# A change to a kernel

A Trainium2 kernel in Tile. Each change is traced through the code before it is run; then its result is given, and at the end why.

## The reference

~~~python
import numpy as np
import jax
import jax.numpy as jnp
def _softmax(x, axis=-1):
    return jax.nn.softmax(x, axis=axis)
def _gelu(x):
    return jax.nn.gelu(x, approximate=True)
def _silu(x):
    return jax.nn.silu(x)
def _sigmoid(x):
    return jax.nn.sigmoid(x)
def _layernorm(x, axis=-1, eps=1e-05):
    m = jnp.mean(x, axis=axis, keepdims=True)
    v = jnp.var(x, axis=axis, keepdims=True)
    return (x - m) / jnp.sqrt(v + eps)
def _scatter_add(tgt, idx, src, axis=0):
    return tgt.at[idx].add(src)
def _segment_sum(src, seg, n):
    return jax.ops.segment_sum(src, seg, n)
kernel_name = 'mk_recurrent_d1_jaxref_r4_19e06c'
def setup_inputs(seed: int=0):
    np.random.seed(seed)
    _w = jnp.asarray
    def _L0_attn_setup():
        import jax, jax.numpy as jnp
        import numpy as np
        EMBED_DIM = 256
        NUM_HEADS = 16
        CONTEXT = 250
        MAX_PERIOD = 10000.0
        HEAD_DIM = EMBED_DIM // NUM_HEADS
        def _apply_rope(q, k):
            B, H, T, D = q.shape
            ds = jnp.arange(D // 2, dtype=jnp.float32)
            freqs = jnp.exp(ds * (-np.log(MAX_PERIOD) * 2.0 / D))
            ts = jnp.arange(T, dtype=jnp.float32)
            ang = ts[:, None] * freqs[None, :]
            cos = jnp.cos(ang)
            sin = jnp.sin(ang)
            def rot(x):
                xr = x.reshape(B, H, T, D // 2, 2)
                xa, xb = (xr[..., 0], xr[..., 1])
                ya = xa * cos - xb * sin
                yb = xa * sin + xb * cos
                return jnp.stack([ya, yb], axis=-1).reshape(B, H, T, D)
            return (rot(q), rot(k))
        key = jax.random.key(seed)
        k1, k2, k3 = jax.random.split(key, 3)
        B, T = (2, 512)
        query = jax.random.normal(k1, (B, T, EMBED_DIM), jnp.float32)
        in_proj_w = jax.random.normal(k2, (3 * EMBED_DIM, EMBED_DIM), jnp.float32) * EMBED_DIM ** (-0.5)
        out_proj_w = jax.random.normal(k3, (EMBED_DIM, EMBED_DIM), jnp.float32) * EMBED_DIM ** (-0.5)
        return {'query': query, 'in_proj_w': in_proj_w, 'out_proj_w': out_proj_w}
    _L0_attn_in = _L0_attn_setup()
    def _L0_ffn_setup():
        import jax, jax.numpy as jnp
        import numpy as np
        import math
        D_IN = 256
        FEATURES = (1024, 1024, 256)
        BATCH, SEQ = (8, 512)
        def _conn_dense(kernel_bool, x):
            w = jnp.where(kernel_bool, jnp.float32(1.0), jnp.float32(-1.0))
            return x @ w
        key = jax.random.key(seed)
        kx, kk0, kk1, kk2 = jax.random.split(key, 4)
        x = jax.random.normal(kx, (BATCH, SEQ, D_IN), dtype=jnp.float32)
        k0 = jax.random.randint(kk0, (2 * D_IN, FEATURES[0]), 0, 2).astype(jnp.bool_)
        k1 = jax.random.randint(kk1, (FEATURES[0], FEATURES[1]), 0, 2).astype(jnp.bool_)
        k2 = jax.random.randint(kk2, (FEATURES[1], FEATURES[2]), 0, 2).astype(jnp.bool_)
        s0 = jnp.asarray(1.0 / math.sqrt(2 * D_IN), dtype=jnp.float32)
        s1 = jnp.asarray(1.0 / math.sqrt(FEATURES[0]), dtype=jnp.float32)
        s2 = jnp.asarray(1.0 / math.sqrt(FEATURES[1]), dtype=jnp.float32)
        return {'x': x, 'k0': k0, 'k1': k1, 'k2': k2, 's0': s0, 's1': s1, 's2': s2}
    _L0_ffn_in = _L0_ffn_setup()
    _d = {'L0_attn_query': _L0_attn_in['query'], 'L0_attn_in_proj_w': _L0_attn_in['in_proj_w'], 'L0_attn_out_proj_w': _L0_attn_in['out_proj_w'], 'L0_ffn_k0': _L0_ffn_in['k0'], 'L0_ffn_k1': _L0_ffn_in['k1'], 'L0_ffn_k2': _L0_ffn_in['k2'], 'L0_ffn_s0': _L0_ffn_in['s0'], 'L0_ffn_s1': _L0_ffn_in['s1'], 'L0_ffn_s2': _L0_ffn_in['s2']}
    _x0 = _d['L0_attn_query']
    _d['L0_attn_query'] = jax.random.normal(jax.random.fold_in(jax.random.key(seed), 1), (8, 512, 256), dtype=_x0.dtype)
    del _x0
    return _d
def reference(L0_attn_query, L0_attn_in_proj_w, L0_attn_out_proj_w, L0_ffn_k0, L0_ffn_k1, L0_ffn_k2, L0_ffn_s0, L0_ffn_s1, L0_ffn_s2):
    def _L0_attn_ref(query, in_proj_w, out_proj_w):
        import jax, jax.numpy as jnp
        import numpy as np
        EMBED_DIM = 256
        NUM_HEADS = 16
        CONTEXT = 250
        MAX_PERIOD = 10000.0
        HEAD_DIM = EMBED_DIM // NUM_HEADS
        def _apply_rope(q, k):
            B, H, T, D = q.shape
            ds = jnp.arange(D // 2, dtype=jnp.float32)
            freqs = jnp.exp(ds * (-np.log(MAX_PERIOD) * 2.0 / D))
            ts = jnp.arange(T, dtype=jnp.float32)
            ang = ts[:, None] * freqs[None, :]
            cos = jnp.cos(ang)
            sin = jnp.sin(ang)
            def rot(x):
                xr = x.reshape(B, H, T, D // 2, 2)
                xa, xb = (xr[..., 0], xr[..., 1])
                ya = xa * cos - xb * sin
                yb = xa * sin + xb * cos
                return jnp.stack([ya, yb], axis=-1).reshape(B, H, T, D)
            return (rot(q), rot(k))
        B, T, E = query.shape
        H, D = (NUM_HEADS, HEAD_DIM)
        proj = query @ in_proj_w.T
        qkv = proj.reshape(B, T, 3, H, D)
        q = jnp.transpose(qkv[:, :, 0], (0, 2, 1, 3))
        k = jnp.transpose(qkv[:, :, 1], (0, 2, 1, 3))
        v = jnp.transpose(qkv[:, :, 2], (0, 2, 1, 3))
        q, k = _apply_rope(q, k)
        pos = jnp.arange(T)
        delta = pos[:, None] - pos[None, :]
        mask = (delta >= 0) & (delta < CONTEXT)
        scores = jnp.einsum('bhtd,bhsd->bhts', q, k) * D ** (-0.5)
        scores = jnp.where(mask[None, None, :, :], scores, jnp.finfo(scores.dtype).min)
        attn = jax.nn.softmax(scores, axis=-1)
        x = jnp.einsum('bhts,bhsd->bhtd', attn, v)
        x = jnp.transpose(x, (0, 2, 1, 3)).reshape(B, T, E)
        return x @ out_proj_w.T
    def _L0_ffn_ref(x, k0, k1, k2, s0, s1, s2):
        import jax, jax.numpy as jnp
        import numpy as np
        import math
        D_IN = 256
        FEATURES = (1024, 1024, 256)
        BATCH, SEQ = (8, 512)
        def _conn_dense(kernel_bool, x):
            w = jnp.where(kernel_bool, jnp.float32(1.0), jnp.float32(-1.0))
            return x @ w
        h = jnp.concatenate([x, -x], axis=-1)
        h = s0 * _conn_dense(k0, h)
        h = jax.nn.relu(h) * 2
        h = s1 * _conn_dense(k1, h)
        h = jax.nn.relu(h) * 2
        h = s2 * _conn_dense(k2, h)
        return h
    x = L0_attn_query
    xn = _layernorm(x, axis=-1)
    s = _L0_attn_ref(xn, L0_attn_in_proj_w, L0_attn_out_proj_w)
    g = _silu(_L0_ffn_ref(xn, L0_ffn_k0, L0_ffn_k1, L0_ffn_k2, L0_ffn_s0, L0_ffn_s1, L0_ffn_s2))
    x = x + s * g
    return x
~~~

## The kernel

This version passes the check below.

~~~python
import heapq
import itertools
from contextlib import ExitStack
import concourse.bass as bass
import concourse.tile as tile
from concourse import mybir
from concourse.bass import ds, ts
from concourse.masks import make_identity
from concourse._compat import with_exitstack
F32 = mybir.dt.float32
F32R = mybir.dt.float32r
U8 = mybir.dt.uint8
AF = mybir.ActivationFunctionType
ALU = mybir.AluOpType
HEADS = 16
CONTEXT = 250
MAX_PERIOD = 10000.0
EPS = 1e-5
MASKED = -1e30
LEAST, MOST = 1e-20, 1e30
@with_exitstack
def tile_attention_times_gated_ffn(
    ctx: ExitStack,
    tc: tile.TileContext,
    x: bass.AP,
    w_qkv: bass.AP,
    w_o: bass.AP,
    k0: bass.AP,
    k1: bass.AP,
    k2: bass.AP,
    s: bass.AP,
    rope: bass.AP,
    out: bass.AP,
):
    nc = tc.nc
    P = 128
    B, T, E = x.shape
    H = HEADS
    D = E // H
    NT = T // P
    EC = E // P
    F0, F1 = k0.shape[1], k1.shape[1]
    NF0, NF1 = F0 // P, F1 // P
    SEEN = (CONTEXT + P) // 2 * 2
    WIN = 3 * P
    NG = H // 4
    assert CONTEXT <= 2 * P and D == 16 and EC == 2 and NT == 4 and NG == 4
    const = ctx.enter_context(tc.tile_pool(name="const", bufs=1))
    xpool = ctx.enter_context(tc.tile_pool(name="xpool", bufs=3))
    one = ctx.enter_context(tc.tile_pool(name="one", bufs=1))
    stacks = ctx.enter_context(tc.tile_pool(name="stacks", bufs=2))
    turned = ctx.enter_context(tc.tile_pool(name="turned", bufs=1))
    work = ctx.enter_context(tc.tile_pool(name="work", bufs=2))
    small = ctx.enter_context(tc.tile_pool(name="small", bufs=4))
    hpool = ctx.enter_context(tc.tile_pool(name="hpool", bufs=1))
    dram = ctx.enter_context(tc.tile_pool(name="dram", bufs=2, space=bass.MemoryType.DRAM))
    PSUM = bass.MemoryType.PSUM
    ps_s = ctx.enter_context(tc.tile_pool(name="ps_s", bufs=2, space=PSUM))
    ps_o = ctx.enter_context(tc.tile_pool(name="ps_o", bufs=1, space=PSUM))
    ps_m = ctx.enter_context(tc.tile_pool(name="ps_m", bufs=3, space=PSUM))
    xs = {}
    def load_x(b, t):
        xs[b, t] = xpool.tile([P, E], F32, tag=f"x{t}", name=f"x_{b}_{t}")
        nc.sync.dma_start(xs[b, t], x[b, ts(t, P), :])
    raw = ctx.enter_context(ExitStack())
    raw_pool = raw.enter_context(tc.tile_pool(name="raw", bufs=1))
    s_sb = const.tile([P, 3], F32, name="s_sb")
    wqkv_sb = const.tile([P, EC, 3 * E], F32, name="wqkv_sb")
    wo_sb = const.tile([P, EC, E], F32, name="wo_sb")
    rope_sb = const.tile([P, 2, T], F32, name="rope_sb")
    kb0 = raw_pool.tile([P, 2 * EC, F0], U8, name="kb0")
    kb1 = raw_pool.tile([P, NF0, F1], U8, name="kb1")
    kb2 = raw_pool.tile([P, NF1, E], U8, name="kb2")
    nc.scalar.dma_start(s_sb, s.partition_broadcast(P))
    nc.scalar.dma_start(kb0, k0.rearrange("(c p) f -> p c f", p=P))
    for t in range(NT):
        load_x(0, t)
    nc.scalar.dma_start(wqkv_sb, w_qkv.rearrange("(c p) f -> p c f", p=P))
    nc.sync.dma_start(rope_sb, rope.rearrange("i p t -> p i t"))
    nc.sync.dma_start(kb1, k1.rearrange("(c p) f -> p c f", p=P))
    nc.sync.dma_start(kb2, k2.rearrange("(c p) f -> p c f", p=P))
    nc.sync.dma_start(wo_sb, w_o.rearrange("(c p) f -> p c f", p=P))
    ident = const.tile([P, P], F32, name="ident")
    make_identity(nc, ident)
    ones = const.tile([P, 1], F32, name="ones")
    nc.gpsimd.memset(ones, 1.0)
    minus_half = const.tile([P, NT], F32, name="minus_half")
    nc.gpsimd.memset(minus_half, -0.5)
    v_pads = []
    for i in range(2):
        vp = const.tile([P, NT, H * (D + 1) + D], F32, name=f"v_pad{i}")
        nc.gpsimd.memset(vp, 1.0)
        v_pads.append(vp)
    counts = const.tile([P, B], F32, name="counts")
    w0_sb = const.tile([P, EC, F0], F32R, name="w0_sb")
    w1_sb = const.tile([P, NF0, F1], F32R, name="w1_sb")
    w2_sb = const.tile([P, NF1, E], F32R, name="w2_sb")
    sgn = const.tile([P, 3], F32, name="sgn")
    sgn2 = const.tile([P, 3], F32, name="sgn2")
    sgnn = const.tile([P, 3], F32, name="sgnn")
    scales = const.tile([P, 2], F32, name="scales")
    def signs():
        nc.vector.tensor_scalar(sgn2, s_sb, 0.0, None, ALU.is_gt)
        nc.vector.tensor_scalar(sgnn, s_sb, 0.0, None, ALU.is_lt)
        nc.vector.tensor_tensor(sgn, sgn2, sgnn, ALU.subtract)
        nc.vector.tensor_scalar(sgn2, sgn, 2.0, None, ALU.mult)
        nc.vector.tensor_scalar(sgnn, sgn, -1.0, None, ALU.mult)
    def make_w0(c):
        nc.vector.tensor_tensor(w0_sb[:, c], kb0[:, c], kb0[:, EC + c], ALU.subtract)
    def make_w1(c, engine):
        if engine is nc.scalar:
            nc.scalar.activation(
                w1_sb[:, c], kb1[:, c], AF.Identity, bias=sgnn[:, 1:2], scale=sgn2[:, 1:2]
            )
        else:
            engine.tensor_scalar(
                w1_sb[:, c], kb1[:, c], sgn2[:, 1:2], sgnn[:, 1:2], ALU.mult, ALU.add
            )
    def make_w2():
        nc.gpsimd.tensor_scalar(w2_sb, kb2, 2.0, -1.0, ALU.mult, ALU.add)
        mag = small.tile([P, 3], F32, tag="mag", name="mag")
        nc.vector.tensor_tensor(mag, s_sb, sgn, ALU.mult)
        nc.vector.tensor_scalar(
            mag[:, 0:1], mag[:, 0:1], 8.0, mag[:, 1:2], ALU.mult, ALU.mult
        )
        nc.vector.tensor_tensor(scales[:, 0:1], mag[:, 0:1], s_sb[:, 2:3], ALU.mult)
        nc.vector.tensor_scalar(scales[:, 1:2], scales[:, 0:1], -1.0, None, ALU.mult)
    SEQ = 42.0
    L1, L2, L3 = 0.87, 3.45, 1.87
    states = {}
    def run(pieces):
        clock, count_, due = 0.0, itertools.count(), []
        def follow(at, more):
            for delay, f in more if isinstance(more, list) else ():
                heapq.heappush(due, (at + delay, next(count_), f))
        for _, cost, f in sorted(pieces, key=lambda piece: piece[0]):
            while due and due[0][0] <= clock:
                at, _, g = heapq.heappop(due)
                follow(at, g())
            more = f()
            clock += cost
            follow(clock, more)
        while due:
            at, _, g = heapq.heappop(due)
            follow(at, g())
    def stats(b):
        st = states[b] = {"v": v_pads[b % 2]}
        mv = small.tile([P, NT, 2], F32, tag="mv", name=f"mv_{b}")
        rstd = small.tile([P, NT], F32, tag="rstd", name=f"rstd_{b}")
        for t in range(NT):
            bn = small.tile([P, 6], F32, tag="bn", name=f"bn_{b}_{t}")
            nc.vector.bn_stats(bn, xs[b, t])
            nc.vector.bn_aggr(mv[:, t, :], bn)
        nc.vector.tensor_scalar(rstd, mv[:, :, 1], EPS, None, ALU.add)
        nc.gpsimd.tensor_tensor(rstd, rstd, minus_half, ALU.pow)
        st["mv"], st["rstd"] = mv, rstd
    def norm(b, t):
        st = states[b]
        xn = st["xn", t] = work.tile([P, E], F32, tag="xn", name=f"xn_{b}_{t}")
        nc.vector.tensor_scalar(
            xn, xs[b, t], st["mv"][:, t, 0:1], st["rstd"][:, t : t + 1],
            ALU.subtract, ALU.mult,
        )
    def turn_x(b, t):
        st = states[b]
        xn = st.pop(("xn", t))
        if t == 0:
            st["xT"] = one.tile([P, EC, T], F32, tag="xT", name=f"xT_{b}")
            for p in "hl":
                st["x" + p] = one.tile([P, EC, T], F32R, tag="x" + p, name=f"x{p}_{b}")
        pt = ps_m.tile([P, EC, P], F32, tag="mm", name=f"xnT_ps_{b}_{t}")
        for c in range(EC):
            nc.tensor.transpose(pt[:, c, :], xn[:, ts(c, P)], ident)
        hi, lo = (st["x" + p][:, :, ts(t, P)] for p in "hl")
        def parts_():
            nc.scalar.mul(hi, pt, sgn[:, 0:1])
            nc.vector.tensor_copy(st["xT"][:, :, ts(t, P)], pt)
        def low():
            nc.vector.scalar_tensor_tensor(
                lo, pt, sgn[:, 0:1], hi.bitcast(F32), ALU.mult, ALU.subtract
            )
        return [(0.0, parts_), (0.5, low)]
    def project_v(b, t):
        st = states[b]
        v = ps_m.tile([P, H, D], F32, tag="mm", name=f"v_ps_{b}_{t}")
        for c in range(EC):
            nc.tensor.matmul(
                v.rearrange("p h d -> p (h d)"),
                st["xT"][:, c, ts(t, P)],
                wqkv_sb[:, c, 2 * E :],
                start=(c == 0),
                stop=(c == EC - 1),
            )
        vs = st["v"][:, t, : H * (D + 1)].rearrange("p (h d) -> p h d", d=D + 1)
        return [(0.0, lambda: nc.scalar.copy(vs[:, :, 0:D], v))]
    def project(b, what, part):
        st = states[b]
        col = E * "qk".index(what) + P * "ab".index(part)
        ps = ps_m.tile([P, T], F32, tag="mm", name=f"{what}{part}_ps_{b}")
        for c in range(EC):
            nc.tensor.matmul(
                ps, wqkv_sb[:, c, ds(col, P)], st["xT"][:, c, :],
                start=(c == 0), stop=(c == EC - 1),
            )
        m = turned.tile(
            [P, 2, T], F32, tag=f"m{part}", name=f"m_{what}{part}_{b}",
            bufs=2 if part == "a" else 1,
        )
        st[what, part] = m
        def times(i):
            nc.vector.tensor_tensor(
                m[:, i], ps, rope_sb[:, i if part == "a" else 1 - i], ALU.mult
            )
        def both():
            times(0)
            times(1)
            if part == "b":
                return [
                    (1.4, lambda: rotate(b, what)),
                    (4.0, lambda: split_hi(b, what)),
                    (5.1, lambda: split_lo(b, what)),
                ]
        return [(0.0, both)]
    def rotate(b, what):
        st = states[b]
        m, n = st[what, "a"], st.pop((what, "b"))
        for i, op in enumerate((ALU.subtract, ALU.add)):
            nc.gpsimd.tensor_tensor(m[:, i], m[:, i], n[:, i], op)
    def to_dram(b, what, part, tile_):
        st = states[b]
        for turn in range(2 if what == "q" else 1):
            if part == 0:
                st["dram", what, turn] = dram.tile(
                    [P, 4, T], F32, tag=f"{what}{turn}", name=f"d{what}{turn}_{b}"
                )
            nc.sync.dma_start(
                st["dram", what, turn][:, ds(2 * (part ^ turn), 2), :], tile_.bitcast(F32)
            )
    def split_hi(b, what):
        st = states[b]
        hi = st["hi"] = turned.tile([P, 2, T], F32R, tag="hi", name=f"{what}h_{b}")
        nc.scalar.copy(hi, st[what, "a"])
        to_dram(b, what, 0, hi)
    def split_lo(b, what):
        st = states[b]
        m = st.pop((what, "a"))
        lo = m.bitcast(F32R)
        nc.vector.tensor_tensor(lo, m, st["hi"].bitcast(F32), ALU.subtract)
        to_dram(b, what, 1, lo)
    def stack(b, g):
        st = states[b]
        for what in ("k0", "q0", "q1"):
            t = stacks.tile([P, T], F32R, tag=what, name=f"{what}_{b}_{g}")
            rows = st["dram", what[0], int(what[1])][32 * g : 32 * g + 32]
            nc.sync.dma_start(t.bitcast(F32), rows.rearrange("p n t -> (p n) t"))
            st[what, g] = t
    def prepare(b):
        if b == 0:
            at = dict(stats=-40, norm=-38, x=-36, k=0, q=3, v=9)
            dx, dp, dv = 1.0, 1.5, 1.5
        else:
            at = dict(stats=9, norm=13.5, x=15, k=21, q=24, v=28)
            dx, dp, dv = 1.3, 1.5, 1.6
            at = {n: SEQ * (b - 1) + f for n, f in at.items()}
        out = [(at["stats"], 0, lambda: stats(b))]
        for t in range(NT):
            out += [
                (at["norm"] + dx * t, 0, lambda t=t: norm(b, t)),
                (at["x"] + dx * t, 0.25, lambda t=t: turn_x(b, t)),
                (at["v"] + dv * t, 0.87, lambda t=t: project_v(b, t)),
            ]
        for what in "kq":
            out += [
                (at[what], 1.75, lambda w=what: project(b, w, "a")),
                (at[what] + dp, 1.75, lambda w=what: project(b, w, "b")),
            ]
        return out
    def layer(b, name, src, w, f, part=0, parts_=1):
        st = states[b]
        nc_in = w.shape[1]
        if f == 0:
            for p in "hl":
                st[name + p] = hpool.tile(
                    [P, NF0, T], F32R, tag=f"{name}{p}", name=f"{name}{p}_{b}"
                )
        if part == 0:
            st["h"] = ps_m.tile([P, T], F32, tag="mm", name=f"h_ps_{b}_{f}")
        ph = st["h"]
        for c in range(nc_in * part // parts_, nc_in * (part + 1) // parts_):
            for i, p in enumerate("hl"):
                nc.tensor.matmul(
                    ph, w[:, c, ts(f, P)], st[src + p][:, c, :],
                    start=(c == 0 and i == 0), stop=(c == nc_in - 1 and i == 1),
                )
        if part + 1 < parts_:
            return
        hi, lo = (st[name + p][:, f, :] for p in "hl")
        def low():
            nc.vector.scalar_tensor_tensor(
                lo, ph, 0.0, hi.bitcast(F32), ALU.max, ALU.subtract
            )
        return [(0.0, lambda: nc.scalar.activation(hi, ph, AF.Relu)), (0.6 if f + 1 < NF0 else 0.0, low)]
    def last(b, t, at_once):
        st = states[b]
        pz = ps_m.tile([P, E], F32, tag="mm", name=f"z_ps_{b}_{t}")
        for c in range(NF1):
            for i, p in enumerate("hl"):
                nc.tensor.matmul(
                    pz, st["h2" + p][:, c, ts(t, P)], w2_sb[:, c, :],
                    start=(c == 0 and i == 0), stop=(c == NF1 - 1 and i == 1),
                )
        gate = st["gate", t] = one.tile([P, E], F32, tag=f"gate{t}", name=f"gate_{b}_{t}")
        den = st["den", t] = one.tile([P, E], F32, tag=f"den{t}", name=f"den_{b}_{t}")
        def ends():
            nc.scalar.activation(den, pz, AF.Exp, scale=scales[:, 1:2])
            nc.vector.tensor_scalar(gate, pz, scales[:, 0:1], None, ALU.mult)
        def add():
            nc.gpsimd.tensor_scalar(den, den, 1.0, None, ALU.add)
            return [(0.9, lambda: gate_ready(b, t))] if at_once else None
        return [(0.0, ends), (0.5, add)]
    def gate_ready(b, t):
        st = states[b]
        gate, den = st["gate", t], st.pop(("den", t))
        nc.vector.reciprocal(den, den)
        return [(1.8, lambda: nc.gpsimd.tensor_tensor(gate, gate, den, ALU.mult))]
    def last_at(b, t):
        return SEQ * (b + 1) + (2 * L1 * (t + 1) + L3 * t if b + 1 < B else L3 * t)
    def late(b, t):
        return SEQ * (b + 1) + (31.0 + 3.5 * t if b + 2 < B else 18.0 + 2.5 * t)
    def finish_ffn(b, t, at_once):
        out = [(last_at(b, t), L3, lambda: last(b, t, at_once))]
        if not at_once:
            out.append((late(b, t) - 3.5, 0, lambda: gate_ready(b, t)))
        return out
    def ffn(b):
        now = SEQ * b + (NT * L3 if b == 0 else 0)
        out = []
        for f in range(NF0):
            out.append((now, L1, lambda f=f: layer(b, "h1", "x", w0_sb, f)))
            now += L1
            if f % 2 and b > 0:
                now += L3
        for f in range(NF1):
            for i in range(2):
                out.append(
                    (now, L2 / 2, lambda f=f, i=i: layer(b, "h2", "h1", w1_sb, f, i, 2))
                )
                now += L2 / 2
        return out
    seen = [min(SEEN, T - j * P) for j in range(NT)]
    parts = [[(0, 0)], [(1, 0)], [(2, 0), (3, seen[2])]]
    assert seen[2] + seen[3] == WIN and seen[2] == 2 * P
    steps = [(g, i) for g in range(NG) for i in range(len(parts))]
    pending = []
    def scores(b, g, i):
        st = states[b]
        n = sum(seen[j] for j, _ in parts[i])
        p = probs.tile([P, 4, WIN], F32, tag="p", name=f"p_{b}_{g}_{i}")
        sc = [
            ps_s.tile([P, 2, T], F32, tag="sc", name=f"sc_{b}_{g}_{i}_{half}")
            for half in range(2)
        ]
        for j, off in parts[i]:
            for turn in range(2):
                for r in range(4):
                    row = slice(32 * r, 32 * r + 32)
                    nc.tensor.matmul(
                        sc[r // 2][:, r % 2, ds(off, seen[j])],
                        st["k0", g][row, ts(j, P)],
                        st[f"q{turn}", g][row, ds(j * P, seen[j])],
                        start=(turn == 0),
                        stop=(turn == 1),
                        skip_group_check=True,
                    )
        def exps():
            for half in range(2):
                nc.scalar.activation(
                    p[:, 2 * half : 2 * half + 2, :n], sc[half][:, :, :n], AF.Exp,
                    scale=D ** -0.5,
                )
            return [(1.6, lambda: mask(i, p))]
        return p, exps
    def mask(i, p):
        for j, off in parts[i]:
            block = p[:, :, ds(off, P)]
            nc.gpsimd.affine_select(
                out=block, in_=block, compare_op=ALU.is_ge, fill=0.0,
                base=0, pattern=[[0, 4], [1, P]], channel_multiplier=-1,
            )
            if seen[j] > CONTEXT:
                block = p[:, :, ds(off + CONTEXT, seen[j] - CONTEXT)]
                nc.gpsimd.affine_select(
                    out=block, in_=block, compare_op=ALU.is_ge,
                    fill=0.0, base=-1, pattern=[[0, 4], [-1, seen[j] - CONTEXT]],
                    channel_multiplier=1,
                )
    def values(b, g, i, p):
        st = states[b]
        if i == 0:
            st["po"] = ps_o.tile([P, T], F32, tag="po", name=f"po_{b}_{g}")
        po = st["po"]
        for j, off in parts[i]:
            for r in range(4):
                nc.tensor.matmul(
                    po[32 * r : 32 * r + 32, ds(j * P, seen[j])],
                    st["v"][:, j, ds((4 * g + r) * (D + 1), 2 * D)],
                    p[:, r, ds(off, seen[j])],
                    start=(j == 0),
                    stop=(j == NT - 1),
                    skip_group_check=True,
                )
        if i + 1 == len(parts):
            keep(b, g, po)
    def keep(b, g, po):
        oT = outs.tile([P, T], F32, tag=f"oT{g}", name=f"oT_{b}_{g}")
        nc.scalar.copy(oT, po)
        states[b]["oT", g] = oT
    def flush():
        if pending:
            values(*pending.pop())
    def step(b, g, i):
        p, exps = scores(b, g, i)
        had = len(pending)
        flush()
        pending.append((b, g, i, p))
        return [(-0.7 if had else 0.0, exps)]
    def attention(b, among):
        first, end = SEQ * b + (17.5 if b == 0 else 0.0), ends_at(b)
        inside = sorted((at, cost) for at, cost, _ in among if first <= at < end)
        whole = sum(cost for _, cost in inside)
        times, done = [], 0.0
        for at, cost in inside:
            if len(times) < len(steps) and done * len(steps) >= whole * len(times):
                times.append(at - 0.01)
            done += cost
        out = []
        for n, (g, i) in enumerate(steps):
            out.append((times[n], 1.25, lambda g=g, i=i: step(b, g, i)))
            if i == 0:
                before = times[n - 3] + 0.01 if g else first - (10.0 if b else 2.0)
                out.append((before, 0, lambda g=g: stack(b, g)))
        if b + 1 == B:
            out.append((end, 0.7, flush))
        return out
    def ends_at(b):
        return SEQ * b + (29.0 if b + 1 == B else SEQ)
    def normalise(b, t):
        st = states[b]
        pn = ps_m.tile([P, H, 2 * D], F32, tag="mm", name=f"o_ps_{b}_{t}")
        for g in range(NG):
            nc.tensor.transpose(
                pn[:, 4 * g : 4 * g + 4, :].rearrange("p h d -> p (h d)"),
                st["oT", g][:, ts(t, P)],
                ident,
            )
        if t == 0:
            st["inverse"] = small.tile([P, NT, H], F32, tag="inverse", name=f"inverse_{b}")
        rs = st["inverse"][:, t, :].rearrange("p (h one) -> p h one", one=1)
        o = work.tile([P, H, D], F32, tag="xn", name=f"o_{b}_{t}")
        st["o", t] = o.rearrange("p h d -> p (h d)")
        def divide():
            nc.vector.reciprocal(rs, pn[:, :, D : D + 1])
            nc.vector.tensor_tensor(
                o, pn[:, :, 0:D], rs.to_broadcast([P, H, D]), ALU.mult
            )
        return [(0.0, divide)]
    def turn_o(b, t):
        st = states[b]
        o = st.pop(("o", t))
        pn = ps_m.tile([P, EC, P], F32, tag="mm", name=f"on_ps_{b}_{t}")
        for c in range(EC):
            nc.tensor.transpose(pn[:, c, :], o[:, ts(c, P)], ident)
        if t == 0:
            st["onT"] = one.tile([P, EC, T], F32, tag="onT", name=f"onT_{b}")
        return [
            (0.0, lambda: nc.vector.tensor_copy(st["onT"][:, :, ts(t, P)], pn))
        ]
    def project_o(b, t):
        st = states[b]
        pp = ps_m.tile([P, E], F32, tag="mm", name=f"att_ps_{b}_{t}")
        for c in range(EC):
            nc.tensor.matmul(
                pp, st["onT"][:, c, ts(t, P)], wo_sb[:, c, :],
                start=(c == 0), stop=(c == EC - 1),
            )
        def product():
            y = st["gate", t]
            nc.vector.tensor_tensor(y, pp, y, ALU.mult)
            return [(0.5, store)]
        def store():
            y = st.pop(("gate", t))
            nc.gpsimd.tensor_tensor(y, y, xs[b, t], ALU.add)
            nc.sync.dma_start(out[b, ts(t, P), :], y)
        return [(0.0 if b + 1 < B else 2.5, product)]
    def count(b):
        inverse = states[b]["inverse"].rearrange("p t h -> p (t h)")
        inside = small.tile([P, NT * H], F32, tag="inside", name=f"inside_{b}")
        nc.vector.tensor_scalar(inside, inverse, 1 / MOST, None, ALU.is_ge)
        nc.vector.scalar_tensor_tensor(
            inside, inverse, 1 / LEAST, inside, ALU.is_le, ALU.mult,
            accum_out=counts[:, b : b + 1],
        )
    def finish(b, first):
        out = []
        for t in range(NT):
            t0 = first + 2.2 * t
            t2 = late(b, t) if b + 1 < B else last_at(b, t + 1) + 0.1
            out += [
                (t0, 0.45, lambda t=t: normalise(b, t)),
                (t0 + 3.3, 0.25, lambda t=t: turn_o(b, t)),
                (t2, 0.87, lambda t=t: project_o(b, t)),
            ]
        out.append((first + 2.2 * NT, 0, lambda: count(b)))
        return out
    probs = outs = None
    def swap():
        nonlocal probs, outs
        raw.close()
        probs = ctx.enter_context(tc.tile_pool(name="probs", bufs=2))
        outs = ctx.enter_context(tc.tile_pool(name="outs", bufs=1))
    everything = [(-41, 0, signs), (-12, 0, make_w2), (-5, 0, swap)]
    for c in range(EC):
        everything.append((-39 + 0.1 * c, 0, lambda c=c: make_w0(c)))
    for c in range(NF0):
        everything.append(
            (-20 + c, 0, lambda c=c: make_w1(c, nc.gpsimd if c % 2 else nc.scalar))
        )
    for b in range(B):
        everything += prepare(b) + ffn(b)
        for t in range(NT):
            everything += finish_ffn(b, t, b + 1 == B)
            if b + 1 < B:
                at = SEQ * b + 1.5 if b else 2.0
                everything.append((at + t, 0, lambda b=b, t=t: load_x(b + 1, t)))
        everything += finish(b, ends_at(b) + 1.2)
    for b in range(B):
        everything += attention(b, everything)
    ET = mybir.EngineType
    with tc.manual_schedule(engines={ET.PE, ET.DVE, ET.Activation, ET.Pool, ET.SP}):
        run(everything)
    total = ps_m.tile([1, B], F32, tag="mm", name="total")
    nc.tensor.matmul(total, ones, counts, start=True, stop=True)
    found_f = small.tile([1, 1], F32, tag="found", name="found_f")
    nc.vector.tensor_reduce(found_f, total, mybir.AxisListType.X, ALU.add)
    whole = small.tile([1, 1], mybir.dt.int32, tag="whole", name="whole")
    nc.vector.tensor_copy(whole, found_f)
    n_rows = P * B * NT * H
    found = nc.values_load(whole[0:1, 0:1], min_val=0, max_val=n_rows)
    def shifted(b, g, t, r, po):
        st = states[b]
        row = slice(32 * r, 32 * r + 32)
        j0 = max(0, t - 2)
        n = (t + 1 - j0) * P
        h = 4 * g + r
        sc = ps_s.tile([P, 2, T], F32, tag="sc", name=f"f_sc_{b}_{t}_{h}")
        for turn in range(2):
            nc.tensor.matmul(
                sc[:, 0, :n],
                st[f"q{turn}", g][row, ts(t, P)],
                st["k0", g][row, ds(j0 * P, n)],
                start=(turn == 0),
                stop=(turn == 1),
            )
        p = probs.tile([P, 4, WIN], F32, tag="p", name=f"f_p_{b}_{t}_{h}")
        x_, e, eT = p[:, 0, :n], p[:, 1, :n], p[:, 2, :]
        nc.scalar.copy(x_, sc[:, 0, :n])
        off = (t - j0) * P
        nc.gpsimd.affine_select(
            out=x_, in_=x_, compare_op=ALU.is_ge, fill=MASKED,
            base=off, pattern=[[-1, n]], channel_multiplier=1,
        )
        nc.gpsimd.affine_select(
            out=x_, in_=x_, compare_op=ALU.is_ge, fill=MASKED,
            base=CONTEXT - 1 - off, pattern=[[1, n]], channel_multiplier=-1,
        )
        top = small.tile([P, 1], F32, tag="top", name=f"f_top_{b}_{t}_{h}")
        nc.vector.tensor_reduce(top, x_, mybir.AxisListType.X, ALU.max)
        nc.vector.tensor_scalar(x_, x_, top, None, ALU.subtract)
        nc.scalar.activation(e, x_, AF.Exp, scale=D ** -0.5)
        pt = ps_s.tile([P, 2, T], F32, tag="sc", name=f"f_pt_{b}_{t}_{h}")
        for j in range(n // P):
            nc.tensor.transpose(pt[:, 0, ts(j, P)], e[:, ts(j, P)], ident)
        nc.scalar.copy(eT[:, :n], pt[:, 0, :n])
        for j in range(n // P):
            nc.tensor.matmul(
                po[32 * r : 32 * r + 32, ts(t, P)],
                st["v"][:, j0 + j, ds(h * (D + 1), 2 * D)],
                eT[:, ts(j, P)],
                start=(j == 0),
                stop=(j == n // P - 1),
            )
    with tc.If(found < n_rows):
        for b in range(B):
            for t in range(NT):
                load_x(b, t)
            run(prepare(b))
            run(ffn(b))
            for t in range(NT):
                run(finish_ffn(b, t, True))
            for g in range(NG):
                stack(b, g)
                po = ps_o.tile([P, T], F32, tag="po", name=f"f_po_{b}_{g}")
                for t in range(NT):
                    for r in range(4):
                        shifted(b, g, t, r, po)
                keep(b, g, po)
            run(finish(b, 0))
def _rope(t, d):
    import numpy as np
    i = np.arange(d // 2, dtype=np.float32)
    freqs = np.exp(i * np.float32(-np.log(MAX_PERIOD) * 2.0 / d)).astype(np.float32)
    ang = np.arange(t, dtype=np.float32)[:, None] * freqs[None, :]
    both = np.stack([np.cos(ang).T, np.sin(ang).T])
    return np.tile(both, (1, HEADS, 1)).astype(np.float32)
def kernel(**inputs):
    import numpy as np
    import concourse.bacc as bacc
    from concourse.bass_utils import run_bass_kernel_spmd
    given = {k: np.asarray(v) for k, v in inputs.items()}
    x = given["L0_attn_query"]
    B, T, E = x.shape
    D = E // HEADS
    pairs = np.arange(E).reshape(HEADS, D // 2, 2).transpose(2, 0, 1).reshape(-1)
    order = np.concatenate([pairs, E + pairs, 2 * E + np.arange(E)])
    laid_out = {
        "x": x,
        "w_qkv": given["L0_attn_in_proj_w"][order].T,
        "w_o": given["L0_attn_out_proj_w"].T,
        "k0": given["L0_ffn_k0"],
        "k1": given["L0_ffn_k1"],
        "k2": given["L0_ffn_k2"],
        "s": np.stack([given[f"L0_ffn_s{i}"].reshape(()) for i in range(3)]),
        "rope": _rope(T, D),
    }
    nc = bacc.Bacc(
        "TRN2", target_bir_lowering=False, num_devices=1, dynamic_dma_scratch_size=1024
    )
    arrays, args = {}, []
    for name, a in laid_out.items():
        a = np.ascontiguousarray(a)
        arrays[f"in_{name}_dram"] = a
        args.append(
            nc.dram_tensor(
                f"in_{name}_dram", a.shape, mybir.dt.from_np(a.dtype), kind="ExternalInput"
            ).ap()
        )
    args.append(nc.dram_tensor("out_dram", (B, T, E), F32, kind="ExternalOutput").ap())
    with tile.TileContext(nc) as tc:
        tile_attention_times_gated_ffn(tc, *args)
    r = run_bass_kernel_spmd(nc, [arrays], core_ids=[0])
    return r.results[0]["out_dram"]
~~~

## The check

Each version is built for the chip and then run in the instruction-level simulator with its race detector on. The run must end, and the outputs must be finite and agree with the reference within bounds. A version can fail by a data race, a semaphore race, a deadlock, NaN or inf, wrong values, a read of memory that it has not written, or a refusal by the build. The simulator fills memory that was never written with NaN and refuses most reads of bytes that still belong to an earlier tile. Tile gives a tile its slot at its first write; tiles of one tag take their slots in the order in which the code first writes them, while other ready work may be reordered; a deadlock over slots is found when the kernel is built.

## Change 1, to the kernel above

~~~diff
--- before.py
+++ after.py
@@ -46,7 +46,7 @@
     NG = H // 4
     assert CONTEXT <= 2 * P and D == 16 and EC == 2 and NT == 4 and NG == 4
     const = ctx.enter_context(tc.tile_pool(name="const", bufs=1))
-    xpool = ctx.enter_context(tc.tile_pool(name="xpool", bufs=3))
+    xpool = ctx.enter_context(tc.tile_pool(name="xpool", bufs=1))
     one = ctx.enter_context(tc.tile_pool(name="one", bufs=1))
     stacks = ctx.enter_context(tc.tile_pool(name="stacks", bufs=2))
     turned = ctx.enter_context(tc.tile_pool(name="turned", bufs=1))
@@ -64,14 +64,15 @@
         nc.sync.dma_start(xs[b, t], x[b, ts(t, P), :])
     raw = ctx.enter_context(ExitStack())
     raw_pool = raw.enter_context(tc.tile_pool(name="raw", bufs=1))
-    s_sb = const.tile([P, 3], F32, name="s_sb")
+    s_sb = const.tile([P, 5], F32, name="s_sb")
+    first_half, second_half = s_sb[:, 3:4], s_sb[:, 4:5]
     wqkv_sb = const.tile([P, EC, 3 * E], F32, name="wqkv_sb")
     wo_sb = const.tile([P, EC, E], F32, name="wo_sb")
     rope_sb = const.tile([P, 2, T], F32, name="rope_sb")
     kb0 = raw_pool.tile([P, 2 * EC, F0], U8, name="kb0")
     kb1 = raw_pool.tile([P, NF0, F1], U8, name="kb1")
     kb2 = raw_pool.tile([P, NF1, E], U8, name="kb2")
-    nc.scalar.dma_start(s_sb, s.partition_broadcast(P))
+    nc.scalar.dma_start(s_sb, s)
     nc.scalar.dma_start(kb0, k0.rearrange("(c p) f -> p c f", p=P))
     for t in range(NT):
         load_x(0, t)
@@ -88,10 +89,10 @@
     nc.gpsimd.memset(minus_half, -0.5)
     v_pads = []
     for i in range(2):
-        vp = const.tile([P, NT, H * (D + 1) + D], F32, name=f"v_pad{i}")
+        vp = const.tile([P, NT, H // 2, 3, D], F32, name=f"v_pad{i}")
         nc.gpsimd.memset(vp, 1.0)
         v_pads.append(vp)
-    counts = const.tile([P, B], F32, name="counts")
+    counts = const.tile([P, 2 * B], F32, name="counts")
     w0_sb = const.tile([P, EC, F0], F32R, name="w0_sb")
     w1_sb = const.tile([P, NF0, F1], F32R, name="w1_sb")
     w2_sb = const.tile([P, NF1, E], F32R, name="w2_sb")
@@ -100,8 +101,8 @@
     sgnn = const.tile([P, 3], F32, name="sgnn")
     scales = const.tile([P, 2], F32, name="scales")
     def signs():
-        nc.vector.tensor_scalar(sgn2, s_sb, 0.0, None, ALU.is_gt)
-        nc.vector.tensor_scalar(sgnn, s_sb, 0.0, None, ALU.is_lt)
+        nc.vector.tensor_scalar(sgn2, s_sb[:, 0:3], 0.0, None, ALU.is_gt)
+        nc.vector.tensor_scalar(sgnn, s_sb[:, 0:3], 0.0, None, ALU.is_lt)
         nc.vector.tensor_tensor(sgn, sgn2, sgnn, ALU.subtract)
         nc.vector.tensor_scalar(sgn2, sgn, 2.0, None, ALU.mult)
         nc.vector.tensor_scalar(sgnn, sgn, -1.0, None, ALU.mult)
@@ -119,7 +120,7 @@
     def make_w2():
         nc.gpsimd.tensor_scalar(w2_sb, kb2, 2.0, -1.0, ALU.mult, ALU.add)
         mag = small.tile([P, 3], F32, tag="mag", name="mag")
-        nc.vector.tensor_tensor(mag, s_sb, sgn, ALU.mult)
+        nc.vector.tensor_tensor(mag, s_sb[:, 0:3], sgn, ALU.mult)
         nc.vector.tensor_scalar(
             mag[:, 0:1], mag[:, 0:1], 8.0, mag[:, 1:2], ALU.mult, ALU.mult
         )
@@ -182,17 +183,16 @@
         return [(0.0, parts_), (0.5, low)]
     def project_v(b, t):
         st = states[b]
-        v = ps_m.tile([P, H, D], F32, tag="mm", name=f"v_ps_{b}_{t}")
+        v = ps_m.tile([P, H // 2, 2, D], F32, tag="mm", name=f"v_ps_{b}_{t}")
         for c in range(EC):
             nc.tensor.matmul(
-                v.rearrange("p h d -> p (h d)"),
+                v.rearrange("p n s d -> p (n s d)"),
                 st["xT"][:, c, ts(t, P)],
                 wqkv_sb[:, c, 2 * E :],
                 start=(c == 0),
                 stop=(c == EC - 1),
             )
-        vs = st["v"][:, t, : H * (D + 1)].rearrange("p (h d) -> p h d", d=D + 1)
-        return [(0.0, lambda: nc.scalar.copy(vs[:, :, 0:D], v))]
+        return [(0.0, lambda: nc.scalar.copy(st["v"][:, t, :, 0:3:2, :], v))]
     def project(b, what, part):
         st = states[b]
         col = E * "qk".index(what) + P * "ab".index(part)
@@ -394,6 +394,9 @@
                     fill=0.0, base=-1, pattern=[[0, 4], [-1, seen[j] - CONTEXT]],
                     channel_multiplier=1,
                 )
+    def v_columns(v, j, g, r):
+        of_pair = v[:, j, 4 * (g // 2) + r].rearrange("p three d -> p (three d)")
+        return of_pair[:, ds(D * (g % 2), 2 * D)]
     def values(b, g, i, p):
         st = states[b]
         if i == 0:
@@ -403,27 +406,35 @@
             for r in range(4):
                 nc.tensor.matmul(
                     po[32 * r : 32 * r + 32, ds(j * P, seen[j])],
-                    st["v"][:, j, ds((4 * g + r) * (D + 1), 2 * D)],
+                    v_columns(st["v"], j, g, r),
                     p[:, r, ds(off, seen[j])],
                     start=(j == 0),
                     stop=(j == NT - 1),
                     skip_group_check=True,
                 )
         if i + 1 == len(parts):
-            keep(b, g, po)
+            return [(0.0, lambda: keep(b, g, po))]
     def keep(b, g, po):
-        oT = outs.tile([P, T], F32, tag=f"oT{g}", name=f"oT_{b}_{g}")
-        nc.scalar.copy(oT, po)
-        states[b]["oT", g] = oT
+        st = states[b]
+        if g % 2 == 0:
+            for name, rows in (("V", first_half), ("S", second_half)):
+                tile_ = st["half", name] = outs.tile(
+                    [P, T], F32, tag=f"{name}{g // 2}", name=f"{name}_{b}_{g}",
+                    bufs=2 if name == "V" else 1,
+                )
+                nc.scalar.mul(tile_, po, rows)
+        else:
+            for name, rows in (("V", second_half), ("S", first_half)):
+                tile_ = st[name, g // 2] = st.pop(("half", name))
+                nc.vector.scalar_tensor_tensor(tile_, po, rows, tile_, ALU.mult, ALU.add)
     def flush():
-        if pending:
-            values(*pending.pop())
+        return values(*pending.pop()) if pending else None
     def step(b, g, i):
         p, exps = scores(b, g, i)
         had = len(pending)
-        flush()
+        more = flush() or []
         pending.append((b, g, i, p))
-        return [(-0.7 if had else 0.0, exps)]
+        return [(-0.7 if had else 0.0, exps)] + more
     def attention(b, among):
         first, end = SEQ * b + (17.5 if b == 0 else 0.0), ends_at(b)
         inside = sorted((at, cost) for at, cost, _ in among if first <= at < end)
@@ -444,73 +455,59 @@
         return out
     def ends_at(b):
         return SEQ * b + (29.0 if b + 1 == B else SEQ)
-    def normalise(b, t):
-        st = states[b]
-        pn = ps_m.tile([P, H, 2 * D], F32, tag="mm", name=f"o_ps_{b}_{t}")
-        for g in range(NG):
-            nc.tensor.transpose(
-                pn[:, 4 * g : 4 * g + 4, :].rearrange("p h d -> p (h d)"),
-                st["oT", g][:, ts(t, P)],
-                ident,
-            )
-        if t == 0:
-            st["inverse"] = small.tile([P, NT, H], F32, tag="inverse", name=f"inverse_{b}")
-        rs = st["inverse"][:, t, :].rearrange("p (h one) -> p h one", one=1)
-        o = work.tile([P, H, D], F32, tag="xn", name=f"o_{b}_{t}")
-        st["o", t] = o.rearrange("p h d -> p (h d)")
-        def divide():
-            nc.vector.reciprocal(rs, pn[:, :, D : D + 1])
-            nc.vector.tensor_tensor(
-                o, pn[:, :, 0:D], rs.to_broadcast([P, H, D]), ALU.mult
-            )
-        return [(0.0, divide)]
-    def turn_o(b, t):
-        st = states[b]
-        o = st.pop(("o", t))
-        pn = ps_m.tile([P, EC, P], F32, tag="mm", name=f"on_ps_{b}_{t}")
-        for c in range(EC):
-            nc.tensor.transpose(pn[:, c, :], o[:, ts(c, P)], ident)
-        if t == 0:
-            st["onT"] = one.tile([P, EC, T], F32, tag="onT", name=f"onT_{b}")
-        return [
-            (0.0, lambda: nc.vector.tensor_copy(st["onT"][:, :, ts(t, P)], pn))
-        ]
+    def invert(b, pair, n):
+        part = states[b]["S", pair][:, ts(n, T // 4)]
+        nc.vector.reciprocal(part, part)
+    def divide(b, pair):
+        st = states[b]
+        V, S = st["V", pair], st["S", pair]
+        R = outs.tile([P, T], F32, tag="R", name=f"R_{b}_{pair}")
+        nc.vector.stream_shuffle(R, S, [(n + D) % 32 for n in range(32)])
+        def product():
+            nc.gpsimd.tensor_tensor(V, V, R, ALU.mult)
+            nc.gpsimd.tensor_scalar(R, S, 1 / MOST, None, ALU.is_ge)
+            return [(3.2, count)]
+        def count():
+            n = 2 * b + pair
+            nc.vector.scalar_tensor_tensor(
+                R, S, 1 / LEAST, R, ALU.is_le, ALU.mult, accum_out=counts[:, n : n + 1]
+            )
+        return [(0.7, product)]
     def project_o(b, t):
         st = states[b]
         pp = ps_m.tile([P, E], F32, tag="mm", name=f"att_ps_{b}_{t}")
         for c in range(EC):
             nc.tensor.matmul(
-                pp, st["onT"][:, c, ts(t, P)], wo_sb[:, c, :],
+                pp, st["V", c][:, ts(t, P)], wo_sb[:, c, :],
                 start=(c == 0), stop=(c == EC - 1),
             )
+        xr = work.tile([P, E], F32, tag="xr", name=f"xr_{b}_{t}")
+        nc.sync.dma_start(xr, x[b, ts(t, P), :])
         def product():
             y = st["gate", t]
             nc.vector.tensor_tensor(y, pp, y, ALU.mult)
             return [(0.5, store)]
         def store():
             y = st.pop(("gate", t))
-            nc.gpsimd.tensor_tensor(y, y, xs[b, t], ALU.add)
+            nc.gpsimd.tensor_tensor(y, y, xr, ALU.add)
             nc.sync.dma_start(out[b, ts(t, P), :], y)
         return [(0.0 if b + 1 < B else 2.5, product)]
-    def count(b):
-        inverse = states[b]["inverse"].rearrange("p t h -> p (t h)")
-        inside = small.tile([P, NT * H], F32, tag="inside", name=f"inside_{b}")
-        nc.vector.tensor_scalar(inside, inverse, 1 / MOST, None, ALU.is_ge)
-        nc.vector.scalar_tensor_tensor(
-            inside, inverse, 1 / LEAST, inside, ALU.is_le, ALU.mult,
-            accum_out=counts[:, b : b + 1],
-        )
-    def finish(b, first):
+    def finish(b):
         out = []
         for t in range(NT):
-            t0 = first + 2.2 * t
-            t2 = late(b, t) if b + 1 < B else last_at(b, t + 1) + 0.1
-            out += [
-                (t0, 0.45, lambda t=t: normalise(b, t)),
-                (t0 + 3.3, 0.25, lambda t=t: turn_o(b, t)),
-                (t2, 0.87, lambda t=t: project_o(b, t)),
-            ]
-        out.append((first + 2.2 * NT, 0, lambda: count(b)))
+            at = late(b, t) if b + 1 < B else last_at(b, t + 1) + 0.1
+            out.append((at, 0.87, lambda t=t: project_o(b, t)))
+        return out
+    def divisions(b):
+        out = []
+        for pair in range(2):
+            if b + 1 < B:
+                first, d = (SEQ * b + 29.0, 2.0) if pair == 0 else (SEQ * (b + 1) + 4.2, 2.0)
+            else:
+                first, d = SEQ * b + (19.0 if pair == 0 else 29.8), 1.5
+            for n in range(4):
+                out.append((first + d * n, 0, lambda p=pair, n=n: invert(b, p, n)))
+            out.append((first + d * 4, 0, lambda p=pair: divide(b, p)))
         return out
     probs = outs = None
     def swap():
@@ -532,19 +529,19 @@
             if b + 1 < B:
                 at = SEQ * b + 1.5 if b else 2.0
                 everything.append((at + t, 0, lambda b=b, t=t: load_x(b + 1, t)))
-        everything += finish(b, ends_at(b) + 1.2)
+        everything += divisions(b) + finish(b)
     for b in range(B):
         everything += attention(b, everything)
     ET = mybir.EngineType
     with tc.manual_schedule(engines={ET.PE, ET.DVE, ET.Activation, ET.Pool, ET.SP}):
         run(everything)
-    total = ps_m.tile([1, B], F32, tag="mm", name="total")
+    total = ps_m.tile([1, 2 * B], F32, tag="mm", name="total")
     nc.tensor.matmul(total, ones, counts, start=True, stop=True)
     found_f = small.tile([1, 1], F32, tag="found", name="found_f")
     nc.vector.tensor_reduce(found_f, total, mybir.AxisListType.X, ALU.add)
     whole = small.tile([1, 1], mybir.dt.int32, tag="whole", name="whole")
     nc.vector.tensor_copy(whole, found_f)
-    n_rows = P * B * NT * H
+    n_rows = P * 2 * B * T
     found = nc.values_load(whole[0:1, 0:1], min_val=0, max_val=n_rows)
     def shifted(b, g, t, r, po):
         st = states[b]
@@ -584,7 +581,7 @@
         for j in range(n // P):
             nc.tensor.matmul(
                 po[32 * r : 32 * r + 32, ts(t, P)],
-                st["v"][:, j0 + j, ds(h * (D + 1), 2 * D)],
+                v_columns(st["v"], j0 + j, g, r),
                 eT[:, ts(j, P)],
                 start=(j == 0),
                 stop=(j == n // P - 1),
@@ -604,7 +601,8 @@
                     for r in range(4):
                         shifted(b, g, t, r, po)
                 keep(b, g, po)
-            run(finish(b, 0))
+            run(divisions(b))
+            run(finish(b))
 def _rope(t, d):
     import numpy as np
     i = np.arange(d // 2, dtype=np.float32)
@@ -621,15 +619,20 @@
     B, T, E = x.shape
     D = E // HEADS
     pairs = np.arange(E).reshape(HEADS, D // 2, 2).transpose(2, 0, 1).reshape(-1)
-    order = np.concatenate([pairs, E + pairs, 2 * E + np.arange(E)])
+    by_place = np.arange(E).reshape(2, 2, 4, D).transpose(0, 2, 1, 3).reshape(-1)
+    order = np.concatenate([pairs, E + pairs, 2 * E + by_place])
+    scales = [given[f"L0_ffn_s{i}"].reshape(()) for i in range(3)]
+    s = np.tile(np.array(scales + [0, 0], np.float32), (128, 1))
+    s[:, 3] = np.arange(128) % 32 < D
+    s[:, 4] = 1 - s[:, 3]
     laid_out = {
         "x": x,
         "w_qkv": given["L0_attn_in_proj_w"][order].T,
-        "w_o": given["L0_attn_out_proj_w"].T,
+        "w_o": given["L0_attn_out_proj_w"].T[by_place],
         "k0": given["L0_ffn_k0"],
         "k1": given["L0_ffn_k1"],
         "k2": given["L0_ffn_k2"],
-        "s": np.stack([given[f"L0_ffn_s{i}"].reshape(()) for i in range(3)]),
+        "s": s,
         "rope": _rope(T, D),
     }
     nc = bacc.Bacc(
~~~

### Trace

1. Hunks in order.
- `xpool` goes from 3 to 1 slot per tag `x0..x3`.
- `s_sb` becomes [P,5] with two mask columns, loaded by a plain DMA.
- `v_pad` becomes [P,NT,8,3,16]; `counts` becomes [P,16]; `signs` and `mag` read `s_sb[:, 0:3]`.
- `project_v` copies into slots 0 and 2 of each triple.
- `v_columns` picks 32 stationary columns.
- `keep` is deferred and merges two groups into `V` (2 slots) and `S` (1 slot).
- `normalise`, `turn_o`, `oT`, `onT` and `inverse` go. `invert`, `divide` (shuffle, tag `R`) and `divisions` come.
- `project_o` reads `V` and reloads x into `xr` (2 slots).
- Counting uses 2^20 entries. The host permutes v columns and w_o rows.

2. One slot for `x{t}`: does `load_x(b+1,t)` meet a later reader of `xs[b,t]`? Remaining readers are `stats` and `norm`; `store` now reads `xr`. For b=1, `norm` runs at 13.5..17.4 and `load_x(2,t)` at 43.5+t. For b=0, `norm` is at -38..-35 and the loads at 2..5. Every reader is emitted first, so the SP load waits on earlier DVE work.

3. Masks: who writes columns 3 and 4? `s = np.tile(..., (128, 1))` gives (128,5), and `s[:, 3] = np.arange(128) % 32 < D` gives 1 on rows 0-15 of each quadrant; column 4 is the complement. The single DMA into `s_sb` covers both. The `sgn` tiles remain [P,3] and meet sources of width 3.

4. V layout. `by_place` reshapes (pair, parity, r, d) and transposes to (pair, r, parity, d). The PSUM columns are therefore n=4*pair+r, s=parity, matching `v` as [P,8,2,16]. The destination `[:, t, :, 0:3:2, :]` is [P,8,2,16] with element step 32 between slots, all inside the partition row. Slot 1 retains the memset 1.0. For g=0, r=0 the columns are 0..31 of triple 0: head 0, then ones. For g=1 they are 16..47: ones, then head 4. For g=3, r=3 the triple is 7, columns 16..47: ones, then head 15. These agree with head 4g+r.

5. `keep`. Even g: po rows 0-15 of each quadrant are values and 16-31 sums, so `V = po*first_half` and `S = po*second_half`. Odd g: `V += po*second_half`, `S += po*first_half`. V ends with A values over B values; S has B sums in rows 0-15 and A sums in 16-31. Is any po column unwritten? j=0 writes 0..377, j=1 128..505, j=2 256..511, j=3 384..511; all 512 are covered. The first matmul's start clears the bits of the bank and quadrant, so new columns overwrite, as the Trainium skill's PSUM page states. The DVE form has one PSUM tensor (`po`) and one SBUF tensor, which that page permits.

6. Shuffle: `(n + D) % 32` rotates by 16, the same in either reading of the mask. R rows 0-15 receive the A inverses and rows 16-31 the B inverses, so V*R is right. It stays inside each 32-partition quadrant. S has been inverted in four blocks of 128 columns, covering 512 before the shuffle.

7. `project_o`: V partition 32r+16*parity+d in tile `pair` is flat position 128*pair+32r+16*parity+d, exactly the order of `w_o.T[by_place]` split by `(c p)`. The stationary slice is [128 features, 128 tokens], giving tokens by E.

8. Deferred `keep`: can the key ("S",0) be missing when `invert` runs? `keep(b,1)` comes from the flush in step 6. For b=0 the window 17.5..42 holds 24.15+0.5+7+3.48=35.13 of cost; half is 17.565, reached after the piece at 26.515, so step 6 is at 27.99, before 29. For b=1 the total is 57.0; half is passed after 23.065, giving 23.99, before 71-42=29. For b=7 the total is 33.445; half is passed after 16.165, giving 17.88, before 19. `keep` is due at the clock after the step and is popped before the next piece. Closed, with a thin margin at b=0.

9. Pair 1: `keep(b,3)` is flushed by step 0 of b+1 at 42(b+1)-0.01; inversion starts at +4.2. For b=7 `flush` at +29.0 now returns the deferred keep, and inversion begins at +29.8. The last `divide` is at +35.8, product 0.7 later, ahead of `project_o` at +43.97.

10. Twelve steps need twelve entries in `times`. At b=7 the spacing is 2.787, and no piece costs over 1.87. Entry 11 needs 30.66 done; before the 28.24 piece 31.72 is done. No index runs out.

11. Slots. S0 of b is last read by `count` about 42b+41; the next writer is `keep(b+1,0)`, no earlier than 42(b+1)+8. S1 is released about 42(b+1)+16, before group 2. R is used near 42b+37 and 42(b+1)+12, then at b=7 from 25 and 35.8. V has two slots, and its last reader at 42(b+1)+41.5 precedes the writer two batches on. `po` has one slot, but `keep` is emitted before the next group's first matmul. `xr`: in the final batch xr_3's DMA is emitted before `store` of t=1. Can this lock SP? That Pool add needs xr_1 and product 1, both already emitted, and no later SP instruction, so it proceeds and frees the slot.

12. PSUM slots of `mm` at the end: with pp_0 finished at T, product 0 is due T+2.5 and is emitted before `last(7,3)` at T+2.74. Product 1 is due T+5.24, before pp_3 at T+5.48. No cycle forms.

13. Space, per partition: outs 8 to 14 KiB, v_pads +3, xr +2; xpool -8, onT -4, inverse and inside about -2. The total falls about 3 KiB. PSUM stays 4+1+3=8 banks.

14. Count: S holds 128*512 inverses per pair, 16 pairs: 2^20 = `n_rows`, exact in fp32; each column sum of 512s is 65536. R is overwritten on Pool only after the product read it. The fallback block calls `keep` directly, then `divisions` and `finish`, so all keys exist there.

15. Forecast: no fault followed to a failure. The riskiest access is `invert(0,0,0)` reading `S` at 29; step 6 at 27.99 with its keep due immediately closes it. The remaining doubt is the build's acceptance of `stream_shuffle` on 128 partitions and the stepped slice, which the printed lines do not contradict.

Verdict before the run: it passes the check (chance of passing: 87 in 100).

### Result

The version passed the check.

## Why change 1 passed

A near version produced NaN or inf:

~~~text
NonfiniteError: S_7_0_5913 has 8192 nonfinite elements, 12.5%
~~~

From that version to this one:

~~~diff
--- before.py
+++ after.py
@@ -419,5 +419,5 @@
         if g % 2 == 0:
             for name, rows in (("V", first_half), ("S", second_half)):
-                tile_ = st[name, g // 2] = outs.tile(
+                tile_ = st["half", name] = outs.tile(
                     [P, T], F32, tag=f"{name}{g // 2}", name=f"{name}_{b}_{g}",
                     bufs=2 if name == "V" else 1,
@@ -426,5 +426,5 @@
         else:
             for name, rows in (("V", second_half), ("S", first_half)):
-                tile_ = st[name, g // 2]
+                tile_ = st[name, g // 2] = st.pop(("half", name))
                 nc.vector.scalar_tensor_tensor(tile_, po, rows, tile_, ALU.mult, ALU.add)
     def flush():
@@ -498,9 +498,12 @@
             at = late(b, t) if b + 1 < B else last_at(b, t + 1) + 0.1
             out.append((at, 0.87, lambda t=t: project_o(b, t)))
+        return out
+    def divisions(b):
+        out = []
         for pair in range(2):
             if b + 1 < B:
                 first, d = (SEQ * b + 29.0, 2.0) if pair == 0 else (SEQ * (b + 1) + 4.2, 2.0)
             else:
-                first, d = SEQ * b + (16.0 if pair == 0 else 29.8), 1.5
+                first, d = SEQ * b + (19.0 if pair == 0 else 29.8), 1.5
             for n in range(4):
                 out.append((first + d * n, 0, lambda p=pair, n=n: invert(b, p, n)))
@@ -527,5 +530,5 @@
                 at = SEQ * b + 1.5 if b else 2.0
                 everything.append((at + t, 0, lambda b=b, t=t: load_x(b + 1, t)))
-        everything += finish(b)
+        everything += divisions(b) + finish(b)
     for b in range(B):
         everything += attention(b, everything)
@@ -599,4 +602,5 @@
                         shifted(b, g, t, r, po)
                 keep(b, g, po)
+            run(divisions(b))
             run(finish(b))
 def _rope(t, d):
~~~

The fragile place is the first `invert` of pair 0 in the last batch. After `keep(7,0)`, `S` is `po*second_half`, so rows 0-15 of every quadrant are 0. `keep(7,1)` fills them only after step 6, at 294+16.99. The line `first, d = SEQ * b + (19.0 if pair == 0 else 29.8), 1.5` puts the first reciprocal 2.01 later. The zero-delay `keep` is popped before the next piece.

The near version had `16.0`, so `invert(7,0,0)` was emitted before `keep(7,1)`. It took the reciprocal of 64 zero rows by 128 columns: 8192 of 65536 elements, 12.5%. That is exactly the count reported for `S_7_0`. Tile keeps the emitted order of dependent accesses, so the emission was wrong, not the synchronisation.

The near version also published the half-built tile at once, as `st[name, g // 2]`. This version holds it under `st["half", name]` until the odd group takes it with `st.pop`. An early `invert` would then find no `"S", 0` key and stop the build (not run). The deciding rule, that both groups are merged before the reciprocal, comes from the code. The message confirms it.

On a chip. No chip run of this version is shown, and a pass in the simulator leaves that open.

The trace in hindsight. The forecast was right. Step 8 decided it. Its sums recount: 35.13, 57.0 and 33.445. Step 6 is at 27.99, 23.99 and 16.99 against inversions at 29, 29 and 19. The near version's 16.0 falls before 16.99, and the message shows the result.

Step 8 is false in one number, the 17.88 at b=7. `inside` also holds the pieces of cost 0, and `gate_ready(6, 1)` stands at 294+17.0. By then 17.89 of cost is done, more than half of 33.445, so `times.append(at - 0.01)` gives 16.99. The conclusion of the step holds, with a wider margin.

Step 15 named the same kind of access, but at b=0, where the margin is 1.01; at b=7 it is 2.01. The run settles its open doubt: the build accepts `stream_shuffle` on 128 partitions and the stepped slice. It also bears out the slot orders of steps 11 and 12. The fallback in step 14 was likely not taken, so its arithmetic remains not run.

To carry over. When a tile is completed by two deferred writers and then inverted in place at a hand-set schedule time, compute when the second writer is emitted for the first, middle and last batch. Compare each with its own inversion time.
